# A change to a kernel

A Trainium2 kernel in raw Bass. Each change is traced through the code before it is run; then its result is given, and at the end why.

## The inputs

From the reference program:

~~~python
kernel_name = 'mk_adj_preln_d4_adj_64_9318b7'
~~~

The reference program's inputs, by name, type and shape:

~~~text
x: float32 [4096, 64]
adj: float32 [4096, 4096]
L0_gnn_t: float32 [1]
L1_gnn_W: float32 [2, 128, 64]
L2_gnn_weight: float32 [64, 64]
L2_gnn_bias: float32 [64]
L3_gnn_t: float32 [1]
L3_gnn_B: float32 [64, 64]
L3_gnn_W1: float32 [65, 256]
L3_gnn_b1: float32 [256]
L3_gnn_W2: float32 [256, 64]
L3_gnn_b2: float32 [64]
~~~

## The kernel

This version passes the check below. Parts that the changes do not touch are left out, as marked.

~~~python
from contextlib import ExitStack
import numpy as np
import concourse.bass as bass
from concourse import mybir
ALU = mybir.AluOpType
ACT = mybir.ActivationFunctionType
AX_X = mybir.AxisListType.X
F32 = mybir.dt.float32
F16 = mybir.dt.float16
BF16 = mybir.dt.bfloat16
U16 = mybir.dt.uint16
P = 128
N = 4096
D = 64
NT = N // P
W = 512
NC = N // W
TQ = 2
NQ = NT // TQ
BLK = TQ * W
CH = 4 * D
EPS = 1e-5
PRO_GROUPS = 4
SCRATCH = 1024
L0, L1A, L1B, L2, L3 = range(5)
SWEEPS = (L0, L1A, L1B, L3)
PAIRS = NQ // 2
PAIR = 2 * BLK
def cached_pairs(c):
    return (0, 2, 4) if c == 4 else (0, 4)
CACHE_SLOT = {}
for _c in range(NC):
    for _k in cached_pairs(_c):
        for _q in (2 * _k, 2 * _k + 1):
            CACHE_SLOT[_c, _q] = len(CACHE_SLOT)
NSLOTS = len(CACHE_SLOT)
# ... lines 37 to 49 stand in the diff
    return tuple(range(PAIRS)) if p in (L0, L1A, L2) else tuple(range(PAIRS - 1, -1, -1))
def block_at(p, c, b):
    return 2 * pair_order(p, c)[b // 2] + b % 2
LAND = 4
IN_SLOT = {}
LOADS = {(_p, _c): [] for _p in range(5) for _c in range(NC)}
def assign_slots():
# ... lines 57 to 60 left out
    for p in range(5):
        for c in range(NC):
            order = pair_order(p, c)
            here = [(p * NC + c) * PAIRS + i for i in range(PAIRS)]
            for slot in range(LAND):
                if held[slot] and held[slot][0] == ch(p, c):
                    i = order.index(held[slot][1])
# ... lines 68 to 70 left out
            for i, k in enumerate(order):
                if (ch(p, c), 2 * k) in CACHE_SLOT or (p, c, i) in IN_SLOT:
                    continue
                slot = last.index(min(last))
                came[slot] += 1
                LOADS[p, c].append((k, slot, tuple(uses[slot])))
                held[slot], uses[slot], last[slot] = (ch(p, c), k), [(p, c, i)], here[i]
# ... lines 78 to 92 left out
def sweep_no(p, c, i=NQ - 1):
    return NQ * (NC * SWEEPS.index(p) + c) + i
def nat_no(p, c, i=0):
    return {L0: c, L1A: 8 + c, L1B: 16 + 2 * c + i, L2: 32 + 2 * c + i, L3: 48 + c}[p]
def copied_no(p, c, i=0):
    return {L0: c, L1B: 8 + 2 * c + i, L2: 24 + c, L3: 32 + c}[p]
def tr_no(p, c):
    return {L0: c, L1A: 8 + c, L1B: 16 + c, L2: 24 + c}[p]
TOTALS = {L1A: (1, 2, 3, 4, 7, 9, 10, 11, 12, 15), L1B: (0, 5, 6, 8, 13, 14)}
def totals_at(p, c):
    return [b for b in range(NQ) if block_at(p, c, b) in TOTALS.get(p, ())]
def totalled_no(p, c, b):
    first, second = (TQ * len(TOTALS[k]) for k in (L1A, L1B))
    at = TQ * totals_at(p, c).index(b) + TQ
    return (first - 1) * c + at - 1 if p == L1A else (first - 1) * NC + second * c + at
def hop_no(p, c):
    return {L0: c, L1A: 8 + c}[p]
def tanh_no(p, c):
# ... lines 111 to 116 stand in the diff
LEAD = 6
LAG = 3
AHEAD = 3
COUNTS_FIRST = {8 + _i: (2 * _i, 2 * _i + 1) for _i in range(7)}
COUNTS_FIRST[NQ - 1] = (NQ - 2,)
WRING = 4
# ... lines 123 to 128 left out
    return earlier[-1] if earlier else None
LAST = P - 1
def mask_no(p, c, b):
    return (0 if p == L0 else NQ * NC) + NQ * c + b
def evac_no(c, b):
    on_dve = b in evac_on_dve(c)
# ... lines 135 to 147 stand in the diff
         L2: {"tanh": 0, 4: 2, 5: 4, "turn": 8, "turned": 9, 6: 10, 7: 10, 8: 11},
         L3: {0: 0, 1: 1, 4: 3, 5: 5, 6: 6, 7: 8, 8: 10}}
JOINS_L2 = ("join0", "join1")
SUM_STAGES = {"sums": 3, "result": 7, "store": 11}
def stages_after(p, c, b, before, before2):
    def at_block(stages, e):
        return [(k, e) for k, at in stages.items() if at == b]
# ... lines 155 to 171 stand in the diff
def sweep_steps(step, finish):
    for p in range(5):
        for c in range(NC):
            before = (p, c - 1) if c else ((p - 1, NC - 1) if p else None)
            before2 = (p, c - 2) if c > 1 else ((p - 1, NC - 2) if p and c == 0 else None)
            step(p, c, before, before2)
    finish((L3, NC - 1))
def gnn_kernel(nc, x_in, adj_in, left_in_d, wts_in, tri_in, out):
    x1_d = nc.dram_tensor("x1_rows", (P, NT * D), F32, kind="Internal").ap()
    x2_d = nc.dram_tensor("x2_rows", (P, NT * D), F32, kind="Internal").ap()
    x3_d = nc.dram_tensor("x3_rows", (P, NT * D), F32, kind="Internal").ap()
# ... lines 183 to 189 stand in the diff
            return ctx.enter_context(nc.sbuf_tensor(name, shape, dt))
        def psum(name, shape, dt):
            return ctx.enter_context(nc.psum_tensor(name, shape, dt))
        def sem(name):
            return ctx.enter_context(nc.semaphore(name))
        cache = sb("cache", [P, NSLOTS * BLK], F32)
        land = sb("land", [P, LAND, PAIR], F32)
        X = [sb(f"X{i}", [P, NT * D], F32) for i in range(2)]
        uS = sb("uS", [P, MASKS * BLK], BF16)
        wS = sb("wS", [P, WRING * BLK], F16)
        wts = sb("wts", [P, LATE_FROM], F32)
        triA = sb("triA", [P, P], BF16)
        later = sb("later", [P, P], BF16)
# ... lines 203 to 207 left out
        xin = sb("xin", [P, CH], F32)
# ... lines 209 to 219 left out
        Z = wS[:, :].bitcast(F32)
        loS = later[0:NT, :].bitcast(F16)
        loadjS = lowS[:, :].bitcast(F32)
        partS = rowsT[:, :].bitcast(BF16)
        lomostS = partS[0:NT, :].bitcast(U16)
        loweightS = countS[NT:2 * NT, :].bitcast(U16)
# ... lines 226 to 236 stand in the diff
        def pro_group(t, g, n=1):
            return t[:, g * 8 * D:(g + n) * 8 * D]
        accA = psum("accA", [P, 2, W], F32)
        work = psum("work", [P, 6, W], F32)
        spare, nat, tr = work[:, 0:4, :], work[:, 4, :], work[:, 5, :]
# ... lines 242 to 248 stand in the diff
        nat_done, nat_evac, copy_used = sem("nat_done"), sem("nat_evac"), sem("copy_used")
        tr_done, tr_evac = sem("tr_done"), sem("tr_evac")
        h_ready = sem("h_ready")
        x_first, x_ready = sem("x_first"), sem("x_ready")
        hi_rows = sem("hi_rows")
        link = sem("link")
        const_ready = sem("const_ready")
        rows_in, rows_out = sem("rows_in"), sem("rows_out")
        rows_used, rows_ready = sem("rows_used"), sem("rows_ready")
        var_ready, rstd_ready = sem("var_ready"), sem("rstd_ready")
        mean_ready, centred = sem("mean_ready"), sem("centred")
        squared, scaled = sem("squared"), sem("scaled")
        power_ready, biased = sem("power_ready"), sem("biased")
        u_ready = sem("u_ready")
        counted, parts_out, stacked = sem("counted"), sem("parts_out"), sem("stacked")
        count_ready, counts_out = sem("count_ready"), sem("counts_out")
        hop_done, hop_evac, tanh_done = sem("hop_done"), sem("hop_evac"), sem("tanh_done")
        counts_in = [sem(f"counts_in{i}") for i in range(MASKS // 2)]
        left_adj, left_most, left_made, left_out = sem("left_adj"), sem("left_most"), sem("left_made"), sem("left_out")
        left_in = [sem(f"left_in{i}") for i in range(2)]
        hT_out = sem("hT_out")
        hT_in = [sem(f"hT_in{i}") for i in range(2)]
        left_rows = sem("left_rows")
        tri_done = sem("tri_done")
        w_ready, w_ready_dve, w_used, weighed = sem("w_ready"), sem("w_ready_dve"), sem("w_used"), sem("weighed")
        rows_centred, rows_squared, rows_scaled = sem("rows_centred"), sem("rows_squared"), sem("rows_scaled")
        side_step, side_ready = sem("side_step"), sem("side_ready")
        hidden_done, hidden_ready = sem("hidden_done"), sem("hidden_ready")
        intra_done = sem("intra_done")
        def wt(name, lo=0, hi=None, rows=(0, P)):
            a, b = COLS[name]
            of, at = (wts, 0) if a < LATE_FROM else (late_wts, LATE_FROM)
            return of[rows[0]:rows[1], a + lo - at:(b if hi is None else a + hi) - at]
        def tile(x, t):
            return x[:, t * D:(t + 1) * D]
        def chunk(x, c):
            return x[:, c * CH:(c + 1) * CH]
        def halves(c, lo):
            v = X[1][:, c * CH:(c + 1) * CH].bitcast(F16).rearrange("p (t w) -> p t w", w=2 * D)
            return v[:, :, lo:lo + D]
        def tile16(t):
            return X[1][:, t * D:(t + 1) * D].bitcast(F16)
        def block_of(p, c, b):
            what = (ch(p, c), block_at(p, c, b))
            if what in CACHE_SLOT:
                at = CACHE_SLOT[what]
                return cache[:, at * BLK:(at + 1) * BLK]
            at = (b % 2) * BLK
            return land[:, IN_SLOT[p, c, b // 2][0], at:at + BLK]
        def wait_landed(eng, p, c, b, first=False):
            k, q = ch(p, c), block_at(p, c, b)
            if (k, q) not in CACHE_SLOT:
                slot, came = IN_SLOT[p, c, b // 2]
                eng.wait_ge(landed[slot], 16 * came)
            elif p == L0 or first:
                i = cached_pairs(k).index(q // 2)
                eng.wait_ge(cached_in[i], 16 * (cached_before(k, i) + 1))
        def masks(b):
            return uS[:, (b % MASKS) * BLK:(b % MASKS + 1) * BLK]
        def weights(b):
            return wS[:, (b % WRING) * BLK:(b % WRING + 1) * BLK]
# ... lines 310 to 313 left out
        def hidden_rows(c):
            return wS[:, (c % 2) * BLK:(c % 2 + 1) * BLK].bitcast(F32)[:, 0:2 * P]
# ... lines 316 to 329 left out
        def weights_out(eng, ops, c, b):
# ... lines 331 to 334 left out
            else:
                eng.wait_ge(nat_evac, nat_no(L1B, 2 * n + 1) + 1)
            k = tri_pair(n)
            w, of = weights(n).bitcast(U16), work[:, 2 * k:2 * k + 2, :].rearrange("p a b -> p (a b)")
            if b in evac_on_dve(c):
                ops.tensor_scalar(w, of, 0.0, None, ALU.max).then_inc(w_ready_dve, 1)
            else:
                ops.activation(w, of, ACT.Relu).then_inc(w_ready, 1)
# ... lines 343 to 349 stand in the diff
                if g < MASKS // 2:
                    sp.wait_ge(sums_done, 2 * g + 2)
                else:
                    sp.wait_ge(tri_done, 2 * (g - MASKS // 2) + 2)
                c, k = g // PAIRS, pair_order(L2, g // PAIRS)[g % PAIRS]
                at = (2 * g) % MASKS * BLK
                sp.dma_start(uS[LAST:P, at:at + 2 * BLK].rearrange("o (t w) -> o t w", w=W),
                             counts_d[ch(L2, c), 4 * k:4 * k + 4, :].rearrange("(o t) w -> o t w", o=1))\
                    .then_inc(counts_in[g % (MASKS // 2)], 16)
            def left_adjacency(c):
                if c:
                    sp.wait_ge(left_made, c)
                sp.dma_start(loadjS, left_in_d[:, c * W:(c + 1) * W]).then_inc(left_adj, 16)
            def left_over(c):
                if c >= 2:
                    sp.wait_ge(weighed, c - 1)
                sp.dma_start(left_weights(c), left_d[ch(L2, c)]).then_inc(left_in[c % 2], 16)
            def left_rows_of(c):
                sp.wait_ge(copy_used, copied_no(L1B, c, 1) + 1)
                for t in range(4 * c, 4 * c + 4):
                    sp.dma_start(loS[t:t + 1, :], tile16(t)[LAST:P, :]).then_inc(left_rows, 16)
            def keep_rows(c):
                sp.wait_ge(tr_evac, tr_no(L2, c) + 1)
                sp.dma_start(hT_d[ch(L2, c)], rowsT[:, :]).then_inc(hT_out, 16)
            def rows_back(c):
                sp.wait_ge(hT_out, 16 * (ch(L2, c) + 1))
                if c < 3:
                    sp.wait_ge(w_used, NQ * NC - WRING + c % 2 + 1)
                else:
                    sp.wait_ge(hidden_done, c - 1)
                sp.dma_start(hidden_rows(c), hT_d[c]).then_inc(hT_in[c % 2], 16)
            def after_masks(g):
                if issued["keep"] < NC - 2 and g >= PAIRS * (issued["keep"] + 2) + 2:
                    keep_rows(issued["keep"])
                    issued["keep"] += 1
                for i in range(issued["counts"], min(g + AHEAD, PAIRS * NC - 1) + 1):
                    counts_for(i)
                    issued["counts"] = i + 1
                if issued["left"] < NC and g >= PAIRS * (issued["left"] - 1) + 3:
                    left_over(issued["left"])
                    issued["left"] += 1
                if issued["left rows"] < NC and g >= LEFT_ROWS_AT[issued["left rows"]]:
                    left_rows_of(issued["left rows"])
                    issued["left rows"] += 1
            LEFT_ROWS_AT = {NC - 3: 1, NC - 2: 3, NC - 1: 7}
            issued = {"keep": 0, "counts": 0, "left": 2, "left rows": NC - 3}
            def step(p, c, before, before2):
                if p == L2 and c == 0:
                    sp.wait_ge(counts_out, 16 * NC)
                    sp.wait_ge(left_out, 16 * NC)
                    left_over(0)
                    left_over(1)
                    after_masks(-1)
                if p == L3 and c == 0:
# ... lines 404 to 415 stand in the diff
                    load(p, c, k)
                    if (p, c, j) == (L1A, 0, 0):
                        left_adjacency(NC - 1)
                    if p == L1B and c >= 3 and j == 1:
                        left_rows_of(c - 3)
                    if p == L3 and (c, j) == (0, 1):
                        sp.wait_ge(w_used, NQ * NC)
                        sp.dma_start(late_wts, wts_in[:, LATE_FROM:NCOLS]).then_inc(late_wts_in, 16)
                        rows_back(1)
                        rows_back(2)
                    if p == L3 and c >= 3 and j == 0:
                        rows_back(c)
                    for pp, pc, i in uses:
                        if pp == L2 and p == L2:
                            after_masks(PAIRS * pc + i)
            def rows_of(p, c, k):
                at = (ch(p, c) * PAIRS + k) * P
                return adj_in[at:at + P, :]
            def keep_pair(c, k):
                i = cached_pairs(c).index(k)
                at = CACHE_SLOT[c, 2 * k]
                if at >= late_at:
                    sp.wait_ge(swept, sweep_no(L0, 0) + 1)
                    sp.wait_ge(const_ready, 1)
                if c:
                    sp.wait_ge(cached_in[i], 16 * cached_before(c, i))
                sp.dma_start(cache[:, at * BLK:(at + 2) * BLK], rows_of(L0, c, k)).then_inc(cached_in[i], 16)
            def load(p, c, k):
                slot, uses = {what[0]: what[1:] for what in LOADS[p, c]}[k]
                for pp, pc, i in uses:
                    if pp != L2:
                        sp.wait_ge(swept, sweep_no(pp, pc, 2 * i + 1) + 1)
                    if pp in (L0, L2):
                        sp.wait_ge(u_ready, mask_no(pp, pc, 2 * i + 1) + 1)
                    for b in (2 * i, 2 * i + 1):
                        if b in totals_at(pp, pc):
                            sp.wait_ge(totalled, totalled_no(pp, pc, b))
                sp.dma_start(land[:, slot, :], rows_of(p, c, k)).then_inc(landed[slot], 16)
            sweep_steps(step, lambda before: None)
        @block.gpsimd
        def _(pool):
# ... lines 457 to 460 left out
            def layernorm(p, c):
                m = row_no(p, c)
                pool.wait_ge(rows_centred, m + 1)
                nc.gpsimd.tensor_tensor(hS[:, :], tS[:, :], tS[:, :], ALU.mult).then_inc(rows_squared, 1)
                inverse_root(norm_no(p, c), 4)
                pool.wait_ge(rstd_ready, norm_no(p, c) + 1)
                nc.gpsimd.tensor_tensor(rows4(tS), rows4(tS), spread(rstd[:, 0:4]), ALU.mult).then_inc(rows_scaled, 1)
            def side(c):
                out = sideS[:, (c % 2) * CH:(c % 2 + 1) * CH]
# ... lines 470 to 476 stand in the diff
                pool.wait_ge(side_step, 2 * c + 1)
                nc.gpsimd.tensor_tensor(out, out, xin[:, :], ALU.add).then_inc(side_step, 1)
                pool.wait_ge(side_step, 2 * c + 2)
                if c == 0:
                    pool.wait_ge(late_wts_in, 16)
                nc.gpsimd.tensor_tensor(rows4(out), rows4(out), over_tiles("b2"), ALU.add).then_inc(side_ready, 1)
            def split_rows(c):
                hi, lo = halves(c, 0), halves(c, D)
                pool.wait_ge(nat_evac, nat_no(L1B, c, 1) + 1)
                nc.gpsimd.tensor_copy(hi, rows4(natS)).then_inc(hi_rows, 1)
                pool.wait_ge(hi_rows, c + 1)
                nc.gpsimd.tensor_tensor(lo, rows4(natS), hi, ALU.subtract).then_inc(copy_used, 1)
# ... lines 489 to 495 stand in the diff
                        split_rows(before[1])
                if p == L3:
                    side(c)
# ... lines 499 to 504 stand in the diff
                nc.gpsimd.tensor_tensor(t, z, spread(pro_stat(1, g)), ALU.add).then_inc(centred, 1)
            for g in range(1, PRO_GROUPS):
                inverse_root(g, 8, pro_stat(3, g), pro_stat(2, g))
            sweep_steps(step, lambda before: None)
# ... lines 509 to 517 stand in the diff
            def rows_transposed(p, c):
# ... lines 519 to 534 stand in the diff
                        act.wait_ge(intra_done, c + 1)
                        act.wait_ge(swept, sweep_no(p, c) + 1)
                    else:
                        act.wait_ge(swept, sweep_no(p, c) + 1)
                    if nat_no(p, c):
                        act.wait_ge(nat_done, nat_no(p, c))
# ... lines 541 to 545 left out
                if at == {L2: 2, L3: None}.get(p, 3):
# ... lines 547 to 551 left out
                if at == "tanh":
                    act.wait_ge(nat_evac, nat_no(p, c, 0) + 1)
                    if p == L1B:
                        act.wait_ge(copy_used, copied_no(p, c))
                    nc.scalar.activation((hS if p == L1A else natS)[:, :], tS[:, :], ACT.Tanh).then_inc(tanh_done, 1)
                if at == "hopped":
                    act.wait_ge(hop_done, hop_no(p, c) + 1)
                    for of, to in ((0, X[1] if p == L0 else X[0]), (1, Z)):
                        nc.scalar.activation(chunk(to, ch(p, c)).rearrange("p (b t d) -> p b t d", b=2, d=D),
                                             hop_out(of), ACT.Copy).then_inc(hop_evac, 1)
                if at == HT_ACT.get(p, None):
# ... lines 563 to 565 left out
                    if p in (L0, L1A):
                        act.wait_ge(left_made, min(c + 1, NC - 1) if p == L0 else NC)
                    rows_transposed(p, c)
                if at == 8 and p in (L1B, L2):
                    act.wait_ge(nat_done, nat_no(p, c, 1) + 1)
                    if p == L1B:
                        act.wait_ge(copy_used, copied_no(p, c, 1))
                        nc.scalar.activation(natS[:, :], nat[:, 0:CH], ACT.Copy, scale=SCALE).then_inc(nat_evac, 1)
                    else:
                        nc.scalar.activation(chunk(X[0], ch(p, c)), nat_of(p, c)[:, 0:CH], ACT.Copy).then_inc(nat_evac, 1)
                if p == L3 and at in ("tanh0", "tanh1"):
# ... lines 577 to 584 left out
                if at == ("store" if p == L3 else 7) and p in rows_to:
                    if p == L3:
                        act.wait_ge(nat_evac, nat_no(p, c) + 1)
                    elif p == L1B:
# ... lines 589 to 594 left out
                    act.dma_start(chunk(rows_to[p], ch(p, c)), zS[:, :]).then_inc(rows_out, 16)
                if at == "part":
# ... lines 597 to 603 left out
                if at == "weights":
# ... lines 605 to 607 left out
                    nc.scalar.activation(lomostS, countS[0:NT, :], ACT.Relu, bias=wt("full", rows=(0, NT)),
# ... lines 609 to 615 left out
            def step(p, c, before, before2):
                for k, e in early_stages(p, c, before, before2):
                    epilogue(k, e)
                for b in range(NQ):
                    main(p, c, b)
                    for k, e in stages_after(p, c, b, before, before2):
                        epilogue(k, e)
            def finish(before):
                for k, e in last_stages(before):
                    epilogue(k, e)
                act.wait_ge(rows_out, 16 * 4 * NC)
            for g in range(1, PRO_GROUPS):
                act.wait_ge(centred, g)
                nc.scalar.activation(pro_group(pro_sq, g), pro_group(pro, g), ACT.Square).then_inc(squared, 1)
            for g in range(1, PRO_GROUPS):
                act.wait_ge(scaled, g)
                nc.scalar.activation(pro_group(X[0], g), pro_group(pro, g), ACT.Relu, scale=float(np.sqrt(D)))\
# ... lines 633 to 635 left out
        def _(dve):
# ... lines 637 to 644 left out
            def centre(z, t, ntile):
                zv, tv = (a.rearrange("p (t d) -> p t d", d=D) for a in (z, t))
                L(nc.vector.tensor_reduce(st[:, 0:ntile], zv, AX_X, ALU.add))
                return nc.vector.scalar_tensor_tensor(out=tv, in0=spread(st[:, 0:ntile]), scalar=-1.0 / D, in1=zv,
                                                      op0=ALU.mult, op1=ALU.add)
            def variance(s0, ntile):
                L(nc.vector.tensor_reduce(st[:, 8:8 + ntile], s0.rearrange("p (t d) -> p t d", d=D), AX_X, ALU.add))
                nc.vector.tensor_scalar(var[:, 0:ntile], st[:, 8:8 + ntile], D * EPS, None, ALU.add)\
# ... lines 653 to 655 left out
            def variance_rows(p, c):
                dve.wait_ge(rows_squared, row_no(p, c) + 1)
                variance(hS[:, :], 4)
            def norm_rows(p, c, to):
                dve.wait_ge(rows_scaled, row_no(p, c) + 1)
                nc.vector.tensor_scalar(to, tS[:, :], 0.0, float(np.sqrt(D)), ALU.max, ALU.mult).then_inc(h_ready, 1)
            def epilogue(at, e):
                p, c = e
                def hop_added():
# ... lines 665 to 667 left out
                    dve.wait_ge(hop_evac, 2 * hop_no(p - 1, ch(p - 1, ch(p, c))) + 2)
                    parts = nat[:, :].rearrange("p (t h d) -> p h t d", h=2, d=D)
                    L(nc.vector.tensor_tensor(rows4(tS), rows4(chunk(Z, ch(p, c))), parts[:, 0], ALU.add))
                    nc.vector.tensor_tensor(rows4(tS), rows4(tS), parts[:, 1], ALU.add).then_inc(nat_evac, 1)
                if p == L1A:
                    if at == "added":
                        hop_added()
                    return
                k = row_no(p, c)
# ... lines 677 to 683 stand in the diff
                if p == L0:
                    here = chunk(X[0], c)
                    if at == 3:
                        sums_in()
                        if c:
                            dve.wait_ge(h_ready, row_no(p, c - 1) + 1)
                        nc.vector.tensor_tensor(tS[:, :], here, natS[:, :], ALU.mult).then_inc(copy_used, 1)
                        dve.wait_ge(copy_used, copied_no(L0, c) + 1)
# ... lines 692 to 701 stand in the diff
                    if at == 5:
                        dve.wait_ge(rows_ready, c + 1)
                        centre_rows(zS[:, :])
                    if at == 6:
                        variance_rows(p, c)
                    if at == 7:
                        norm_rows(p, c, hS[:, :])
                    if at == "counts":
# ... lines 710 to 713 left out
                        nc.vector.tensor_copy(countS[0:NT, :], spare[0:NT, c % 2, :]).then_inc(count_ready, 1)
                    if at == "left":
                        dve.wait_ge(left_adj, 16 * (c + 1))
                        dve.wait_ge(left_most, c + 1)
                        if c:
                            dve.wait_ge(left_out, 16 * c)
# ... lines 720 to 726 stand in the diff
                            .then_inc(rowsum_ready, 1)
                        hop_added()
                    if at == 3:
                        rows_in_sbuf()
                        rows_written()
                        if p == L1B:
                            dve.wait_ge(tanh_done, tanh_no(p, c) + 1)
                            nc.vector.tensor_tensor(zS[:, :], xin[:, :], natS[:, :], ALU.add).then_inc(copy_used, 1)
                            dve.wait_ge(copy_used, copied_no(p, c, 0) + 1)
                        else:
# ... lines 737 to 739 left out
                            nc.vector.tensor_tensor(rows4(tS), rows4(xin), parts[:, 0], ALU.add).then_inc(copy_used, 1)
                            dve.wait_ge(copy_used, copied_no(p, c, 0) + 1)
                            nc.vector.tensor_tensor(rows4(zS), rows4(tS), parts[:, 1], ALU.add).then_inc(nat_evac, 1)
# ... lines 743 to 748 left out
                else:
                    side = sideS[:, (c % 2) * CH:(c % 2 + 1) * CH]
                    if at == "result":
# ... lines 752 to 754 left out
                        L(nc.vector.tensor_tensor(rows4(tS), rows4(side), parts[:, 0], ALU.add))
                        rows_written()
                        nc.vector.tensor_tensor(rows4(zS), rows4(tS), parts[:, 1], ALU.add).then_inc(nat_evac, 1)
            def main(p, c, b):
                if b in totals_at(p, c):
                    wait_landed(dve, p, c, b, first=True)
                    of, total = block_of(p, c, b), totals(ch(p, c))
                    if p == L1A and b == totals_at(p, c)[0]:
                        if c == 0:
                            dve.wait_ge(counted, NQ * NC)
                        nc.vector.tensor_tensor(total, of[:, 0:W], of[:, W:BLK], ALU.add).then_inc(totalled, 1)
                    else:
                        for i in range(TQ):
# ... lines 768 to 774 stand in the diff
                if p == L2 and b in evac_on_dve(c):
                    weights_out(dve, nc.vector, c, b)
            def mask(p, c, b):
                n = NQ * c + b
                wait_landed(dve, p, c, b)
                if n >= MASKS:
                    dve.wait_ge(counted if p == L0 else tri_done, n - MASKS + 1)
                elif p == L2:
                    dve.wait_ge(sums_done, b + 1)
                rows = P if p == L0 else LAST
                nc.vector.tensor_scalar(masks(b)[0:rows, :], block_of(p, c, b)[0:rows, :], 0.0, None, ALU.not_equal)\
                    .then_inc(u_ready, 1)
            def step(p, c, before, before2):
                if p == L2 and c == 0:
                    for b in range(4):
                        mask(p, c, b)
                    epilogue("added", before)
                    mask(p, c, 4)
                    epilogue(3, before)
                    for b in range(5, LEAD):
                        mask(p, c, b)
                for k, e in early_stages(p, c, before, before2):
                    epilogue(k, e)
                for b in range(NQ):
                    main(p, c, b)
                    for k, e in stages_after(p, c, b, before, before2):
                        epilogue(k, e)
            def finish(before):
# ... lines 803 to 812 stand in the diff
            nc.vector.tensor_scalar(pro_stat(1, 1, PRO_GROUPS - 1), pro_stat(0, 1, PRO_GROUPS - 1), -1.0 / D, None,
                                    ALU.mult).then_inc(mean_ready, 1)
            dve.wait_ge(rstd_ready, 1)
# ... lines 816 to 821 stand in the diff
                                          ALU.add))
                nc.vector.tensor_scalar(pro_stat(2, g), pro_stat(0, g), D * EPS, None, ALU.add).then_inc(var_ready, 1)
            for g in range(1, PRO_GROUPS):
# ... lines 825 to 830 stand in the diff
            nc.vector.tensor_copy(later[:, :], tri_f[:, P:2 * P])
            nc.vector.scalar_tensor_tensor(out=hbias[:, :], in0=wt("w1t"), scalar=wt("t"), in1=wt("b1"),
                                           op0=ALU.mult, op1=ALU.add).then_inc(const_ready, 1)
            sweep_steps(step, finish)
        @block.tensor
        def _(pe):
# ... lines 837 to 850 left out
            def epilogue(at, e):
                p, c = e
                if p == L2 and at in ("join0", "join1") or p == L2 and c == NC - 1 and at == 1:
                    parts = {"join0": (0, 1), "join1": (2, 3)}.get(at, (0, 1, 2, 3))
                    if at != "join1":
# ... lines 856 to 860 left out
                    if at != "join0":
                        last.then_inc(nat_done, 1)
                if p != L2 and at == ("sums" if p == L3 else 1):
                    if p == L1B:
                        pe.wait_ge(totalled, totalled_no(L1B, c, totals_at(L1B, c)[-1]))
# ... lines 866 to 883 left out
                if at == HT_PE.get(p, None):
                    tr_free(tr_no(p, c))
                    if p == L1A:
                        pe.wait_ge(tanh_done, tanh_no(p, c) + 1)
                    else:
                        pe.wait_ge(h_ready, row_no(p, c) + 1)
# ... lines 890 to 895 left out
                if at == {L1B: 6, L2: 8}.get(p):
# ... lines 897 to 906 left out
                if at == "hop":
# ... lines 908 to 910 left out
                    for t in (0, 2, 1, 3):
                        half = (t // 2 * D, t // 2 * D + D)
                        last = nc.tensor.matmul(spare[:, 2 + t // 2, t % 2 * P:(t % 2 + 1) * P],
                                                rows_t(t % 2)[half[0]:half[1], :],
                                                wt("hop0" if p == L0 else "hop1", rows=half), start=True, stop=True)
                    last.then_inc(hop_done, 1)
                if at == "stack":
# ... lines 918 to 920 left out
                if at == "hidden":
# ... lines 922 to 924 left out
                    else:
                        pe.wait_ge(tr_evac, tr_no(L2, NC - 1) + 1)
                        pe.wait_ge(late_wts_in, 16)
# ... lines 928 to 934 left out
                if at == "intra":
# ... lines 936 to 940 left out
            def rows_ready_for(p, part):
                if p == L0:
                    if part < 2:
                        pe.wait_ge(x_first, 1)
                    else:
                        pe.wait_ge(x_ready, part // 2)
                elif p in (L1A, L1B):
                    pe.wait_ge(hop_evac, 2 * hop_no(p - 1, ch(p - 1, part)) + 1)
                else:
                    pe.wait_ge(nat_evac, nat_no(L2, ch(L2, part), 1) + 1)
            def main(p, c, b, before):
                if p == L2:
# ... lines 953 to 955 left out
                    elif c:
# ... lines 957 to 959 left out
                q = block_at(p, c, b)
# ... lines 961 to 963 left out
                for k in range(TQ):
                    last = nc.tensor.matmul(accA[k * D:(k + 1) * D, c % 2, :], tile(X[p % 2], TQ * q + k),
                                            of[:, k * W:(k + 1) * W], start=(b == 0), stop=(b == NQ - 1 and (p, c) != (L3, 0)))
                last.then_inc(swept, 1)
                if p == L0 and c == 0:
                    for k in COUNTS_FIRST.get(b, ()):
                        count(c, k)
                elif p == L0:
                    count(c - (b == 0), (b - 1) % NQ)
            def count(c, b):
                pe.wait_ge(u_ready, mask_no(L0, c, b) + 1)
# ... lines 975 to 981 stand in the diff
            def weights_ready(n):
                c, b = n // NQ, n % NQ
                pe.wait_ge(w_ready_dve if b in evac_on_dve(c) else w_ready, evac_no(c, b) + 1)
            def triangle(c, b):
                n, g = NQ * c + b, PAIRS * c + b // 2
                pe.wait_ge(u_ready, mask_no(L2, c, b) + 1)
# ... lines 988 to 990 left out
                for k in range(TQ):
# ... lines 992 to 994 left out
            def weigh(c, b):
                n, q = NQ * c + b, block_at(L2, c, b)
                weights_ready(n)
                if c == 0 and b % 2 == 0:
                    pe.wait_ge(copy_used, copied_no(L1B, q // 2, 1) + 1)
                if c >= 2 and b == 0:
                    pe.wait_ge(nat_evac, nat_no(L2, c - 2, 1) + 1)
                for k in range(TQ):
                    last = nc.tensor.matmul(accA[:, c % 2, :], tile16(TQ * q + k),
                                            weights(n)[:, k * W:(k + 1) * W].bitcast(BF16),
# ... lines 1005 to 1012 left out
            def step(p, c, before, before2):
                for k, e in early_stages(p, c, before, before2):
                    epilogue(k, e)
                s = NC * p + c
                if p == L1A and c == 0:
                    count(NC - 1, NQ - 1)
                if p == L2 and c == 0:
                    pe.wait_ge(count_ready, NC)
                    pe.wait_ge(hop_evac, 2 * hop_no(L1A, NC - 1) + 2)
                if s >= 2:
                    pe.wait_ge(acc_evac, s - 1)
                if p == L3 and c == 0:
                    for b in range(NQ - LAG, NQ):
                        weigh(before[1], b)
                if p == L3 and c < 2:
                    pe.wait_ge(nat_evac, nat_no(L2, NC - 2 + c, 1) + 1)
                for b in range(NQ):
                    main(p, c, b, before)
                    for k, e in stages_after(p, c, b, before, before2):
# ... lines 1032 to 1035 left out
            pe.wait_ge(wts_in_s, 16)
            sweep_steps(step, finish)
def kernel(x, adj, L0_gnn_t, L1_gnn_W, L2_gnn_weight, L2_gnn_bias, L3_gnn_t, L3_gnn_B, L3_gnn_W1,
# ... lines 1039 to 1044 left out
    blocks = np.ascontiguousarray(host(adj).reshape(NC, W, PAIRS, 2 * TQ, P).transpose(0, 2, 4, 3, 1))
    blocks = blocks.reshape(NC * PAIRS * P, PAIR)
# ... lines 1047 to 1083 left out
    arrays = {"x_rows": x_rows, "adj_blocks": blocks, "adj_left": left, "weights": wts, "triangles": tri}
# ... lines 1085 to 1091 left out
~~~

## The check

Each version is built for the chip and then run in the instruction-level simulator with its race detector on. The run must end, and the outputs must be finite and agree with the reference within bounds. A version can fail by a data race, a semaphore race, a deadlock, NaN or inf, wrong values, a read of memory that it has not written, or a refusal by the build. The simulator fills memory that was never written with NaN and refuses most reads of bytes that still belong to an earlier tile.

## Change 1, to the kernel above

~~~diff
--- before.py
+++ after.py
@@ -37,13 +37,9 @@
 MOST_CACHED = max(len(cached_pairs(_c)) for _c in range(NC))
 def cached_before(c, i):
     return sum(len(cached_pairs(k)) > i for k in range(c))
-L0_LOADS = [(c, k) for c in range(NC) for k in range(PAIRS)]
-for _k in cached_pairs(1):
-    L0_LOADS.remove((1, _k))
-    L0_LOADS.insert(L0_LOADS.index((0, 6)), (1, _k))
 def ch(p, c):
     return NC - 1 - c if p in (L1A, L2) else c
-FIRST = {L1A: (3, 5, 0, 4, 6, 1, 2, 7), L2: (1, 2, 3, 5, 0, 4, 6, 7)}
+FIRST = {L0: (1, 0, 2, 3, 5, 4, 6, 7), L1A: (3, 5, 0, 4, 6, 1, 2, 7), L2: (1, 2, 3, 5, 0, 4, 6, 7)}
 def pair_order(p, c):
     if c == 0 and p in FIRST:
         return FIRST[p]
@@ -111,6 +107,8 @@
     return {L1A: c, L1B: 8 + c}[p]
 def row_no(p, c):
     return {L0: c, L1B: 8 + c, L2: 16 + c, L3: 24 + c}[p]
+def rows_in_no(p, c):
+    return row_no(p, c) - NC
 def norm_no(p, c):
     return PRO_GROUPS + row_no(p, c)
 MASKS = 8
@@ -135,13 +133,14 @@
     return sum((k in evac_on_dve(i)) == on_dve for i in range(c + 1) for k in range(b if i == c else NQ))
 HT_PE = {L0: "turn", L1A: "turn", L1B: "turn", L2: 7}
 HT_ACT = {L0: "turned", L1A: "turned", L1B: "turned", L2: 7}
-ROW_STAGES = {"rows": 0, "hidden": 2, "tanh0": 5, "tanh1": 6, "intra": 9}
+ROWS_L2 = 12
+ROW_STAGES = {"rows": 4, "hidden": 2, "tanh0": 5, "tanh1": 6, "intra": 9}
 ROW_STAGES_0 = {"rows": 11, "hidden": 9, "tanh0": 12, "tanh1": 13, "intra": 15}
-STAGES_L0 = {0: 1, 1: 2, "part": 4, "stack": 6, 3: 7, 4: 9, "counts": 10, 5: 11, "weights": 12, 6: 13, 7: 15,
+STAGES_L0 = {0: 0, 1: 2, "part": 4, "stack": 6, 3: 7, 4: 9, "counts": 10, 5: 11, "weights": 12, 6: 13, 7: 15,
              "left": 16, "turn": 17, "turned": 17, "left out": 18, "hop": 19, "hopped": 20}
 STAGES_L1A = {1: 2, "added": 4, "tanh": 6, "turn": 8, "turned": 9, "hop": 11, "hopped": 13}
-STAGES_L2 = {0: 2, "join0": 4, "join1": 5, 4: 7, 5: 9, 6: 11, 7: 13, 8: 15}
-STAGES_L1B = {0: 1, 1: 3, "added": 5, "tanh": 6, 3: 7, 4: 8, 5: 10, "turn": 12, "turned": 13, 6: 15, 7: 15}
+STAGES_L2 = {0: 2, "join0": 4, "join1": 5, 4: 6, 5: 8, 6: 10, 7: 13, 8: 15}
+STAGES_L1B = {"rows": 1, 1: 3, "added": 5, "tanh": 6, 3: 7, 4: 8, 5: 10, "turn": 12, "turned": 13, 6: 15, 7: 15}
 QUICK = {L1A: {0: 0, 1: 1, 3: 1, 4: 1, 5: 2, 6: 4, 7: 6, "turn": 10, "turned": 10, "hop": 11, "hopped": 12, "part": 13,
                "stack": 14, "counts": 14, "weights": 14, "left": 15, "left out": 15},
          L1B: {1: 1, "added": 2, "tanh": 3, "turn": 5, "turned": 5, "hop": 7, "hopped": 8},
@@ -155,17 +154,20 @@
     if p != L0 and c == 0:
         found = at_block({k: at - NQ for k, at in STAGES_L0.items()}, before2) if p == L1A else []
         found += at_block(QUICK[p], before)
-        return found + at_block(ROW_STAGES_0, (p, c)) if p == L3 else found
+        if p == L3:
+            found += at_block(ROW_STAGES_0, (p, c))
+        return found + at_block({"rows": ROWS_L2}, (p, c)) if p == L2 else found
     if p == L3:
         return at_block(SUM_STAGES, before) + at_block(ROW_STAGES, (p, c))
     if p == L1B:
         return at_block({8: 2}, before2) if before2 and b == 2 else at_block(STAGES_L1B, before)
     stages = {L0: STAGES_L0, L1A: STAGES_L1A, L2: STAGES_L2}[p]
     found = at_block({k: at - NQ for k, at in stages.items()}, before2) if before2 else []
-    return found + (at_block(stages, before) if before else [])
+    found += at_block(stages, before) if before else []
+    return found + at_block({"rows": ROWS_L2}, (p, c)) if p == L2 else found
 def early_stages(p, c, before, before2):
     if p == L2 and c == 0:
-        return [(8, before2), (0, before), (1, before)]
+        return [(8, before2), ("rows", before), (1, before)]
     return []
 def last_stages(before):
     return [(k, before) for k in SUM_STAGES]
@@ -183,7 +185,7 @@
     left_d = nc.dram_tensor("left_weights", (NC, NT, W), U16, kind="Internal").ap()
     hT_d = nc.dram_tensor("rows_transposed", (NC, P, 2 * P), F32, kind="Internal").ap()
     counts_d = nc.dram_tensor("counts", (NC, NT, W), BF16, kind="Internal").ap()
-    rows_from = {L0: x_in, L1B: x1_d, L2: x2_d, L3: x3_d}
+    rows_from = {L1B: x1_d, L2: x2_d, L3: x3_d}
     rows_to = {L0: x1_d, L1B: x2_d, L2: x3_d, L3: out}
     with ExitStack() as ctx:
         def sb(name, shape, dt):
@@ -226,11 +228,11 @@
         late_wts = wS[:, :].bitcast(F32)[:, 2 * W:2 * W + NCOLS - LATE_FROM]
         hidS = uS[:, :].bitcast(F32)[:, 0:2 * W]
         sideS = uS[:, :].bitcast(F32)[:, 2 * W:2 * W + 2 * CH]
-        late_at = NSLOTS - 8
-        x_all = cache[:, late_at * BLK:(late_at + 2) * BLK]
-        pro = cache[:, (late_at + 2) * BLK:(late_at + 4) * BLK]
-        pro_sq = cache[:, (late_at + 4) * BLK:(late_at + 6) * BLK]
-        tri_f = cache[:, (late_at + 6) * BLK:(late_at + 7) * BLK]
+        late_at = NSLOTS - 6
+        pro = cache[:, late_at * BLK:(late_at + 2) * BLK]
+        pro_sq = cache[:, (late_at + 2) * BLK:(late_at + 4) * BLK]
+        tri_f = cache[:, (late_at + 4) * BLK:(late_at + 5) * BLK]
+        x_all = X[1][:, :]
         pro_stats = tri_f[:, 2 * P:2 * P + 4 * NT]
         def pro_stat(k, g, n=1):
             return pro_stats[:, k * NT + g * 8:k * NT + (g + n) * 8]
@@ -242,7 +244,8 @@
         sums_p = tr[:, CH:CH + 4]
         landed = [sem(f"landed{i}") for i in range(LAND)]
         cached_in = [sem(f"cached_in{i}") for i in range(MOST_CACHED)]
-        wts_in_s, tri_in_s, x_in_s, late_wts_in = sem("wts_in"), sem("tri_in"), sem("x_in"), sem("late_wts_in")
+        wts_in_s, tri_in_s, late_wts_in = sem("wts_in"), sem("tri_in"), sem("late_wts_in")
+        x_first_in, x_rest_in = sem("x_first_in"), sem("x_rest_in")
         swept = sem("swept")
         totalled, sums_done, rowsum_ready = sem("totalled"), sem("sums_done"), sem("rowsum_ready")
         acc_evac = sem("acc_evac")
@@ -343,7 +346,8 @@
         block = ctx.enter_context(nc.Block())
         @block.sync
         def _(sp):
-            sp.dma_start(x_all, x_in).then_inc(x_in_s, 16)
+            sp.dma_start(pro_group(x_all, 0), pro_group(x_in, 0)).then_inc(x_first_in, 16)
+            sp.dma_start(pro_group(x_all, 1, PRO_GROUPS - 1), pro_group(x_in, 1, PRO_GROUPS - 1)).then_inc(x_rest_in, 16)
             sp.dma_start(wts[:, :], wts_in[:, 0:LATE_FROM]).then_inc(wts_in_s, 16)
             sp.dma_start(tri_f[:, 0:2 * P], tri_in).then_inc(tri_in_s, 16)
             def counts_for(g):
@@ -404,12 +408,12 @@
                     after_masks(PAIRS * NC - 1)
                     keep_rows(NC - 2)
                 if p == L0:
-                    for cc, k in L0_LOADS[c * PAIRS:(c + 1) * PAIRS]:
-                        if (cc, 2 * k) in CACHE_SLOT:
-                            keep_pair(cc, k)
+                    for k in pair_order(p, c):
+                        if (c, 2 * k) in CACHE_SLOT:
+                            keep_pair(c, k)
                         else:
-                            load(p, cc, k)
-                        if c and (cc, k) == (c, 3):
+                            load(p, c, k)
+                        if c and k == 3:
                             left_adjacency(c - 1)
                     return
                 for j, (k, slot, uses) in enumerate(LOADS[p, c]):
@@ -470,7 +474,7 @@
                 if c >= 2:
                     pool.wait_ge(nat_evac, nat_no(L3, c - 1))
                 pool.wait_ge(nat_evac, nat_no(L2, ch(L2, c), 1) + 1)
-                pool.wait_ge(rows_in, (row_no(L3, c) + 1) * 16)
+                pool.wait_ge(rows_in, (rows_in_no(L3, c) + 1) * 16)
                 pool.wait_ge(rowsum_ready, c + 1)
                 nc.gpsimd.tensor_tensor(rows4(out), rows4(chunk(X[0], c)), spread(rowsum[:, c * 4:(c + 1) * 4]),
                                         ALU.mult).then_inc(side_step, 1)
@@ -489,7 +493,7 @@
             def step(p, c, before, before2):
                 if before and before[0] in (L0, L1B, L2):
                     if before[0] == L2:
-                        pool.wait_ge(rows_in, (row_no(*before) + 1) * 16)
+                        pool.wait_ge(rows_in, (rows_in_no(*before) + 1) * 16)
                         nc.gpsimd.tensor_tensor(rows4(xin), rows4(xin), over_tiles("bias"), ALU.add).then_inc(biased, 1)
                     layernorm(*before)
                     if before[0] == L1B:
@@ -499,6 +503,7 @@
             nc.gpsimd.memset(power[:, :], -0.5).then_inc(power_ready, 1)
             pool.wait_ge(power_ready, 1)
             inverse_root(0, 8)
+            pool.wait_ge(x_rest_in, 16)
             pool.wait_ge(mean_ready, 1)
             for g in range(1, PRO_GROUPS):
                 z, t = (pro_group(a, g).rearrange("p (t d) -> p t d", d=D) for a in (x_all, pro))
@@ -509,9 +514,7 @@
         @block.scalar
         def _(act):
             def xin_read(p, c):
-                if p == L0:
-                    act.wait_ge(rows_used, c + 1)
-                elif p == L3:
+                if p == L3:
                     act.wait_ge(side_ready, c + 1)
                 else:
                     act.wait_ge(copy_used, copied_no(p, c, 0) + 1)
@@ -519,16 +522,15 @@
                 nc.scalar.activation(rowsT[:, :], tr_of(p, c), ACT.Copy).then_inc(tr_evac, 1)
             def epilogue(at, e):
                 p, c = e
-                if at == ("rows" if p == L3 else 0) and p in rows_from:
+                if at == "rows":
+                    made = {L1B: L0, L2: L1B, L3: L2}[p]
                     if c:
                         xin_read(p, c - 1)
-                    elif p != L0:
-                        xin_read({L1B: L0, L2: L1B, L3: L2}[p], NC - 1)
-                    made = {L1B: L0, L2: L1B, L3: L2}.get(p)
-                    if p != L0:
-                        act.wait_ge(rows_out, 16 * (row_no(made, ch(made, ch(p, c))) + 1))
+                    elif p != L1B:
+                        xin_read(made, NC - 1)
+                    act.wait_ge(rows_out, 16 * (row_no(made, ch(made, ch(p, c))) + 1))
                     act.dma_start(xin[:, :], chunk(rows_from[p], ch(p, c))).then_inc(rows_in, 16)
-                if at == {L2: 0, L3: "sums"}.get(p, 1):
+                if at == {L0: 0, L2: 0, L3: "sums"}.get(p, 1):
                     if p == L2:
                         act.wait_ge(weighed, c + 1)
                     elif p == L3:
@@ -677,7 +679,7 @@
                 def sums_in():
                     dve.wait_ge(nat_evac, nat_no(p, c, 0) + 1)
                 def rows_in_sbuf():
-                    dve.wait_ge(rows_in, (k + 1) * 16)
+                    dve.wait_ge(rows_in, (rows_in_no(p, c) + 1) * 16)
                 def rows_written():
                     if k:
                         dve.wait_ge(rows_out, k * 16)
@@ -692,10 +694,9 @@
                         L(nc.vector.tensor_reduce(st[:, 0:4], rows4(tS), AX_X, ALU.add))
                     if at == 4:
                         L(nc.vector.tensor_scalar(st[:, 8:12], st[:, 0:4], -0.01, 1.0, ALU.mult, ALU.add))
-                        rows_in_sbuf()
                         rows_written()
                         nc.vector.scalar_tensor_tensor(out=tS[:, :], in0=here, scalar=-0.1,
-                                                       in1=xin[:, :], op0=ALU.mult, op1=ALU.add).then_inc(rows_used, 1)
+                                                       in1=chunk(x_all, c), op0=ALU.mult, op1=ALU.add).then_inc(rows_used, 1)
                         dve.wait_ge(rows_used, k + 1)
                         nc.vector.tensor_tensor(rows4(zS), rows4(tS), spread(st[:, 8:12]), ALU.add)\
                             .then_inc(rows_ready, 1)
@@ -720,7 +721,7 @@
                         nc.vector.scalar_tensor_tensor(out=loweightS, in0=loadjS, scalar=0.0, in1=lomostS,
                                                        op0=ALU.not_equal, op1=ALU.mult).then_inc(left_made, 1)
                 elif p in (L1B, L2):
-                    at = at - 1 if p == L2 and at not in JOINS_L2 else at
+                    at = at - 1 if p == L2 and isinstance(at, int) else at
                     if at == "added":
                         dve.wait_ge(sums_done, c + 1)
                         nc.vector.tensor_scalar(rowsum[:, c * 4:(c + 1) * 4], sums_p, -1.0, None, ALU.mult)\
@@ -768,7 +769,7 @@
                             dve.wait_ge(totalled, totalled_no(p, c, b) - TQ + i)
                             nc.vector.tensor_tensor(total, total, of[:, i * W:(i + 1) * W], ALU.add)\
                                 .then_inc(totalled, 1)
-                if p == L0:
+                if p == L0 and (c or b >= 4):
                     mask(p, c, b)
                 if p == L2 and NQ * c + b + LEAD < NQ * NC:
                     mask(p, (NQ * c + b + LEAD) // NQ, (b + LEAD) % NQ)
@@ -803,10 +804,11 @@
                 for k, e in last_stages(before):
                     epilogue(k, e)
             t, s0 = pro_group(pro, 0), pro_group(pro_sq, 0)
-            dve.wait_ge(x_in_s, 16)
+            dve.wait_ge(x_first_in, 16)
             L(centre(pro_group(x_all, 0), t, 8))
             L(nc.vector.tensor_tensor(s0, t, t, ALU.mult))
             variance(s0, 8)
+            dve.wait_ge(x_rest_in, 16)
             L(nc.vector.tensor_reduce(pro_stat(0, 1, PRO_GROUPS - 1),
                                       pro_group(x_all, 1, PRO_GROUPS - 1).rearrange("p (t d) -> p t d", d=D), AX_X,
                                       ALU.add))
@@ -816,6 +818,8 @@
             tv = t.rearrange("p (t d) -> p t d", d=D)
             L(nc.vector.tensor_tensor(tv, tv, spread(rstd[:, 0:8]), ALU.mult))
             nc.vector.tensor_scalar(pro_group(X[0], 0), t, 0.0, float(np.sqrt(D)), ALU.max, ALU.mult).then_inc(x_first, 1)
+            for b in range(2):
+                mask(L0, 0, b)
             for g in range(1, PRO_GROUPS):
                 dve.wait_ge(squared, g)
                 L(nc.vector.tensor_reduce(pro_stat(0, g), pro_group(pro_sq, g).rearrange("p (t d) -> p t d", d=D), AX_X,
@@ -825,6 +829,8 @@
                 t = pro_group(pro, g).rearrange("p (t d) -> p t d", d=D)
                 dve.wait_ge(rstd_ready, g + 1)
                 nc.vector.tensor_tensor(t, t, spread(pro_stat(3, g)), ALU.mult).then_inc(scaled, 1)
+                if g < PRO_GROUPS - 1:
+                    mask(L0, 0, g + 1)
             dve.wait_ge(wts_in_s, 16)
             dve.wait_ge(tri_in_s, 16)
             nc.vector.tensor_copy(triA[:, :], tri_f[:, 0:P])
@@ -975,7 +981,7 @@
                 if b == 0 and c >= 2:
                     pe.wait_ge(count_ready, c - 1)
                 for k in range(TQ):
-                    t = TQ * b + k
+                    t = TQ * block_at(L0, c, b) + k
                     last = nc.tensor.matmul(spare[k * D:(k + 1) * D, c % 2, :], later[:, NT - t:NT - t + D],
                                             masks(b)[:, k * W:(k + 1) * W], start=(b == 0), stop=(b == NQ - 1))
                 last.then_inc(counted, 1)
~~~

### Trace

1. Hunks in order.
   - L0_LOADS is removed. `FIRST` gains an L0 order, changing `pair_order`, `block_at` and `LOADS`.
   - `rows_in_no` is new.
   - L0 evacuation moves to block 0. L1B gets "rows":1. L2 "rows" moves to block 12 of its own sweep. L2 stages 4, 5 and 6 move one block earlier. L3 "rows" moves to block 4.
   - `early_stages` replaces 0 with "rows".
   - `rows_from` loses L0.
   - `late_at` is NSLOTS-6 and `x_all` becomes X[1].
   - `x_in_s` splits into `x_first_in` and `x_rest_in`.
   - SP's L0 loop, Pool's waits, ACT's "rows" and evacuation conditions, DVE's L0 stage 4 and its stage shift all change.
   - Four masks move into the DVE prologue.
   - `count` uses `block_at`.

2. Space and aliasing. NSLOTS = (7·2+3)·2 = 34, so `late_at` = 28. `pro` holds slots 28-29, `pro_sq` 30-31, `tri_f` 32. Pair (6,0) sits at 26 and (6,4) at 28. Is 26 now unguarded wrongly? `keep_pair` guards only `at >= late_at`, and nothing of the prologue lies below 28. Pairs (6,4), (7,0) and (7,4) still wait for `swept` 16 and `const_ready`. `pro` is 2048 floats wide, equal to NT*D. No allocation grows.

3. X[1] as x_all. Who overwrites it? ACT "hopped" writes `chunk(X[1], c)` for L0. The last read of chunk c is DVE stage 4 (`in1=chunk(x_all, c)`), at block 9 of sweep c+1. In `STAGES_L0` "hopped" is at stage 20, block 4 of sweep c+2. The chain is rows_used wait, rows_ready, centring, `norm_rows` incrementing h_ready, PE turn waiting on h_ready, tr_done, rows_transposed, hop_done, ACT. For c=0 only chunk 0 is written, while chunks 1 to 7 still hold x. The Pool prologue reads are ordered by `centred`, which ACT waits for, and by Pool's later layernorm. Writes by `halves` come in L1B. Aliases in lines 209-219 are not shown.

4. Input DMAs. DVE waits for `x_first_in` before group 0 and `x_rest_in` before groups 1-3. Pool adds `pool.wait_ge(x_rest_in, 16)` before reading groups 1-3. Each semaphore has one DMA, so two transfers cannot share a count, the danger named in the Trainium skill's DMA page. The L0 stage 4 read follows both waits on DVE. `chunk(x_in, ...)` was sliced in the same manner, so the shape holds.

5. L0 loads, c=0. Order 1,0,2,3,5,4,6,7: pairs 1, 2, 3 and 5 take the four slots, while 0 and 4 go to cache. Pair 6 waits for swept 2 and u_ready 2. Pair 7, over index 2, waits for swept 6 and u_ready 6. Then (1,1) needs u_ready 8, (1,2) needs 10, (1,3) needs 14 and (1,5) needs 16. Mask 9 waits for counted 2, which PE gives at b=8. Mask 13 waits for counted 6, given at b=10; mask 15 for counted 8, given at b=11. PE's blocks through 15 need only pairs already issued, so no cycle forms.

6. Cached semaphores. c=0 raises cached_in[0] and cached_in[1]. c=1 waits for 16 on each before its DMA. c=4 uses k=2 as i=1 after 64, and k=4 as i=2 first. Each increment follows the full previous one, so no wait can be filled by a neighbour. `left_adjacency(c-1)` runs after k==3: at c=2 it waits for left_made 1, made at block 0 of sweep 2; at c=7 it waits for 6, made at block 0 of sweep 7. Neither needs pair 4 of that sweep.

7. Prologue masks. b=0,1 (pair 1, landed) follow x_first; b=2 and b=3 (pair 0, cached_in[0] at 16) follow g=1 and g=2. g=3 adds none. Main skips c=0, b<4, so u_ready counts 0 to 3 once and continues at 4. Does a mask block on PE? n<8 has no wait for L0. `mask` is defined before the prologue code.

8. Count order. `masks(b)` now holds block_at(b), and t uses the same `block_at`. For b=0, t=4,5; for b=2, t=0,1; for b=15, t=30,31. Slice `NT-t : NT-t+D` stays within 96 columns. The b==0 start covers all 64 output rows of each half, so accumulation is order-free. The main matmul uses `TQ * q + k`. `rows_ready_for` with part 1,0 maps to x_first; 2,3 to x_ready 1; 5,4 to 2; 6,7 to 3. The call at 961-963 is left out; L1A already runs a permuted order through it.

9. rows_in counting. Issuers are L1B 0-7, L2 8-15 and L3 16-23. `row_no - NC` gives exactly these. Waits in DVE, Pool bias and side all use it. L0 no longer reads xin, and its rows_in wait is gone with the DMA.

10. xin lifetime. L1B c=0 waits for no xin reader, and none exists. L1B c waits for copy_used 8+2(c-1)+1. L1B 7 comes early in L2 and waits for 21, given at block 7 of sweep 7. L2 c=0 at block 12 waits for 23 and rows_out 256; ACT issues that store at QUICK 7:10, before block 12. Could 23 be met without DVE's chunk 7 read? The Pool split of 7 needs layernorm 7, which follows that read. L2 c waits for 24+c from DVE stage 4 at block 6 of sweep c, before block 12. Pool's in-place bias precedes that DVE read; the `biased` wait in 737-739 is not printed.

11. L3 rows. c=0 at block 11 waits for copy_used 32 and the L2 store of c=7, issued at block 8. c≥1 at block 4 waits for side_ready c. side(c-1) needs older results (chunk c-3) and its own rows_in. The result of chunk c comes at block 7 of the next sweep, so a later load starves nothing.

12. Evacuation stages. L0 ACT at==0 waits for the full sweep c and nat_done c; PE transposes remain at 1. No DVE stage 0 or 1 exists for L0. L1A and L1B keep 1, L2 keeps 0. It now precedes "turned" of the older chunk (block 1), yet its waits do not depend on "turned". accA bank c%2 is free of the next sweep's writes. Is every string stage safe on DVE? `isinstance(at, int)` protects "rows" from `at - 1`, and the joins remain strings.

13. L2 stages 4:6, 5:8, 6:10. join1 on PE is at block 5, before DVE at 6; rows_written needs the previous store at block 13 of the previous sweep. Norm at 13 and the transpose at 13 are unchanged. `stages_after` returns L2 rows once per sweep, including c=0 and c=7; L1B's b==2 special case loses nothing, as its rows are at 1.

14. Weighing. No fault is found. The riskiest new access is x kept in X[1] while hops overwrite it chunk by chunk; it is closed by `pe.wait_ge(h_ready, row_no(p, c) + 1)` ahead of the hop. The remaining doubt is unprinted aliases and waits. The forecast is that the version passes.

Verdict before the run: it passes the check (chance of passing: 88 in 100).

### Result

The version failed with a data race.

~~~text
RaceCondition: Single-core race (core 0)
READ(later) without proper synchronization with prior op WRITE(later) which is DVE instruction #24, but this READ is only synchronized with DVE instructions through #20.
Prior Instruction I-2219 : DVE TensorCopy out=[dt.bfloat16@later_set:[[128, 128], [1, 128]]] in=[dt.float32@cache_set+32896:[[34816, 128], [1, 128]]] 
Current Instruction I-4282 :  PE Matmult wait:S[u_ready]>=1 out=[dt.float32@work_set:[[3072, 64], [1, 512]]] in=[dt.bfloat16@uS_set:[[8192, 128], [1, 512]], dt.bfloat16@later_set+28:[[128, 128], [1, 64]]] start_tensor_calc=True stop_tensor_calc=False tile_size=(128, 64) tile_position=(0, 0) 
~~~

## Trying a fix

PE's matmul in `count` reads `later` (offset 28 = NT - 4, so t = 4 and block 0). It waits only for `u_ready` 1, and PE is synchronized with DVE only through #20, while `nc.vector.tensor_copy(later[:, :], ...)` is DVE #24. Before the change every mask followed the prologue constants, so any `u_ready` count also covered `later`. The added `for b in range(2): mask(L0, 0, b)` and `mask(L0, 0, g + 1)` raise counts 1 to 4 ahead of that copy. A repair must order PE's first count behind the copy and keep the early masks. `const_ready` is raised by the last prologue instruction, after the copy. One wait at count (0, 0) suffices, since PE runs every other count later; moving the copy earlier would instead hold the first masks for `tri_in_s`.

~~~diff
--- before.py
+++ after.py
@@ -978,4 +978,6 @@
                     count(c - (b == 0), (b - 1) % NQ)
             def count(c, b):
+                if (c, b) == (0, 0):
+                    pe.wait_ge(const_ready, 1)
                 pe.wait_ge(u_ready, mask_no(L0, c, b) + 1)
                 if b == 0 and c >= 2:
~~~

The first reader of `later` now waits for an increment that DVE gives after writing it, and later PE reads follow in queue order. DVE reaches `const_ready` without waiting for `counted` or `swept`: its four early masks need only pairs 1 and 0, which SP issues at once. PE meets the new wait at block 8, so no cycle forms. The space totals and counts stay as they were. The remaining risk is a second fault in left-out lines that this race hid. Chance of passing: 87 in 100.

The patched version passed the check.

The run confirms that ordering PE's first `count` behind `const_ready` removes the race and that no second fault stood behind it in the simulator; the patched version was not run on a chip. The patch cures the fault. It gives up only the chance for PE to go past `count(0, 0)`, at block 8, before the constants are made. The early masks and every other hunk stay.

## Why change 1 failed

The deciding rule is the check's own: a read must be ordered after the write it depends on. Before the change the place of the masks on DVE's queue, behind the constants, gave that order. The Trainium skill's architecture page calls unsynchronised access by independent engines a real hazard. DVE also waits for `tri_in_s` before the copy, so a chip could multiply by stale `later` (not run).

The trace in hindsight. Step 7 went wrong. It followed the moved masks, found that `u_ready` counts 0 to 3 once, and asked only whether `mask` would block on PE. It took for granted that `u_ready` still meant everything it had meant before. Step 8 then computed the very operand, t = 4, 5 with the slice of `later`, but checked only its bounds and did not ask whether it had been written by then.

The printed code showed the fault. `COUNTS_FIRST` puts counts 0 and 1 at block 8, and the `x_ready` values that step 8 lists cannot cover a copy placed after all the `scaled` increments. Step 14 named `X[1]` as the riskiest access instead, where the `h_ready` chain does hold. The arithmetic of steps 2, 5 and 10 recounts correctly.

Step 13 has a harmless slip: it puts the L2 norm at block 13, unchanged. DVE shares this branch between L1B and L2 and takes one off the integer L2 stages. L1B has to norm by its stage 5 to come ahead of its "turn", so the L2 norm is most likely key 6, which the change moved from block 11 to block 10; those lines are not printed. The patched version passed with that move in place.

To carry over. When an instruction that raises a semaphore is moved earlier on its engine, list every buffer that the waiting engine reads after that wait. Check that each writer of them that used to precede the increment still does, or that its write is ordered before the read in some other way, by an existing wait or a new one.
